# Redundant semaphore waits added through a small helper on the sync, gpsimd and vector streams of the attention and expert phases

A Trainium2 kernel in raw Bass, reviewed for correctness before it was run.

## The reference

~~~python
import numpy as np
import jax
import jax.numpy as jnp
def _softmax(x, axis=-1):
    return jax.nn.softmax(x, axis=axis)
def _gelu(x):
    return jax.nn.gelu(x, approximate=True)
def _silu(x):
    return jax.nn.silu(x)
def _sigmoid(x):
    return jax.nn.sigmoid(x)
def _layernorm(x, axis=-1, eps=1e-05):
    m = jnp.mean(x, axis=axis, keepdims=True)
    v = jnp.var(x, axis=axis, keepdims=True)
    return (x - m) / jnp.sqrt(v + eps)
def _scatter_add(tgt, idx, src, axis=0):
    return tgt.at[idx].add(src)
def _segment_sum(src, seg, n):
    return jax.ops.segment_sum(src, seg, n)
kernel_name = 'mk_prb_d1_jaxref_r4_d99979'
def setup_inputs(seed: int=0):
    np.random.seed(seed)
    _w = jnp.asarray
    def _L0_attn_setup():
        import math
        import jax, jax.numpy as jnp
        import numpy as np
        N_EMBD = 256
        N_HEAD = 16
        HEAD_DIM = N_EMBD // N_HEAD
        def alibi_slopes(n_heads):
            start = 2.0 ** (-2.0 ** (-(math.log2(n_heads) - 3)))
            return np.array([start * start ** i for i in range(n_heads)], dtype=np.float32)
        key = jax.random.key(seed)
        k1, k2, k3 = jax.random.split(key, 3)
        B, T, C = (2, 512, N_EMBD)
        x = jax.random.normal(k1, (B, T, C), dtype=jnp.float32)
        w_attn = jax.random.normal(k2, (3 * C, C), dtype=jnp.float32) * (1.0 / math.sqrt(C))
        w_proj = jax.random.normal(k3, (C, C), dtype=jnp.float32) * (1.0 / math.sqrt(C))
        return {'x': x, 'w_attn': w_attn, 'w_proj': w_proj}
    _L0_attn_in = _L0_attn_setup()
    def _L0_ffn_setup():
        import jax, jax.numpy as jnp
        import numpy as np
        K = 2
        CAP_FACTOR = 1.25
        key = jax.random.key(seed)
        ks = jax.random.split(key, 6)
        B, T, C, H, E = (8, 512, 256, 1024, 8)
        return {'x': jax.random.normal(ks[0], (B, T, C), dtype=jnp.float32), 'Wr': jax.random.normal(ks[1], (C, E), dtype=jnp.float32) * 0.02, 'W1': jax.random.normal(ks[2], (E, C, H), dtype=jnp.float32) * 0.02, 'b1': jax.random.normal(ks[3], (E, H), dtype=jnp.float32) * 0.02, 'W2': jax.random.normal(ks[4], (E, H, C), dtype=jnp.float32) * 0.02, 'b2': jax.random.normal(ks[5], (E, C), dtype=jnp.float32) * 0.02}
    _L0_ffn_in = _L0_ffn_setup()
    _d = {'L0_attn_x': _L0_attn_in['x'], 'L0_attn_w_attn': _L0_attn_in['w_attn'], 'L0_attn_w_proj': _L0_attn_in['w_proj'], 'L0_ffn_Wr': _L0_ffn_in['Wr'], 'L0_ffn_W1': _L0_ffn_in['W1'], 'L0_ffn_b1': _L0_ffn_in['b1'], 'L0_ffn_W2': _L0_ffn_in['W2'], 'L0_ffn_b2': _L0_ffn_in['b2']}
    _x0 = _d['L0_attn_x']
    _d['L0_attn_x'] = jax.random.normal(jax.random.fold_in(jax.random.key(seed), 1), (32, 512, 256), dtype=_x0.dtype)
    del _x0
    return _d
def reference(L0_attn_x, L0_attn_w_attn, L0_attn_w_proj, L0_ffn_Wr, L0_ffn_W1, L0_ffn_b1, L0_ffn_W2, L0_ffn_b2):
    def _L0_attn_ref(x, w_attn, w_proj):
        import math
        import jax, jax.numpy as jnp
        import numpy as np
        N_EMBD = 256
        N_HEAD = 16
        HEAD_DIM = N_EMBD // N_HEAD
        def alibi_slopes(n_heads):
            start = 2.0 ** (-2.0 ** (-(math.log2(n_heads) - 3)))
            return np.array([start * start ** i for i in range(n_heads)], dtype=np.float32)
        B, T, C = x.shape
        H, D = (N_HEAD, HEAD_DIM)
        qkv = x @ w_attn.T
        q, k, v = jnp.split(qkv, 3, axis=-1)
        q = q.reshape(B, T, H, D).transpose(0, 2, 1, 3)
        k = k.reshape(B, T, H, D).transpose(0, 2, 1, 3)
        v = v.reshape(B, T, H, D).transpose(0, 2, 1, 3)
        att = jnp.einsum('bhqd,bhkd->bhqk', q, k) * (1.0 / math.sqrt(D))
        pos = jnp.arange(T)
        rel = pos[None, :] - pos[:, None]
        slopes = jnp.asarray(alibi_slopes(H))[:, None, None]
        causal = rel <= 0
        bias = jnp.where(causal, slopes * rel, -jnp.inf)
        att = att + bias[None]
        att = jax.nn.softmax(att, axis=-1)
        y = jnp.einsum('bhqk,bhkd->bhqd', att, v)
        y = y.transpose(0, 2, 1, 3).reshape(B, T, C)
        return y @ w_proj.T
    def _L0_ffn_ref(x, Wr, W1, b1, W2, b2):
        import jax, jax.numpy as jnp
        import numpy as np
        K = 2
        CAP_FACTOR = 1.25
        B, T, C = x.shape
        E = Wr.shape[1]
        capacity = int(T / E * CAP_FACTOR)
        probs = jax.nn.softmax(x @ Wr, axis=-1)
        topk_probs, topk_experts = jax.lax.top_k(probs, K)
        S = T * K
        e_flat = topk_experts.reshape(B, S)
        p_flat = topk_probs.reshape(B, S)
        x_rep = jnp.repeat(x, K, axis=1)
        onehot = jax.nn.one_hot(e_flat, E, dtype=jnp.int32)
        pos_all = jnp.cumsum(onehot, axis=1) - onehot
        pos = jnp.take_along_axis(pos_all, e_flat[..., None], axis=-1)[..., 0]
        keep = pos < capacity
        pos_c = jnp.minimum(pos, capacity - 1)
        b_idx = jnp.broadcast_to(jnp.arange(B)[:, None], (B, S))
        buf = jnp.zeros((E, B, capacity, C), dtype=x.dtype)
        buf = buf.at[e_flat, b_idx, pos_c].add(x_rep * keep[..., None].astype(x.dtype))
        h = jax.nn.relu(jnp.einsum('ebnc,ech->ebnh', buf, W1) + b1[:, None, None, :])
        y = jnp.einsum('ebnh,ehc->ebnc', h, W2) + b2[:, None, None, :]
        y_tok = y[e_flat, b_idx, pos_c]
        y_tok = y_tok * keep[..., None].astype(x.dtype) * p_flat[..., None]
        out = y_tok.reshape(B, T, K, C).sum(axis=2)
        return out
    x = L0_attn_x
    xn = _layernorm(x, axis=-1)
    x = x + _L0_attn_ref(xn, L0_attn_w_attn, L0_attn_w_proj) + _L0_ffn_ref(xn, L0_ffn_Wr, L0_ffn_W1, L0_ffn_b1, L0_ffn_W2, L0_ffn_b2)
    return x
_drawn_inputs = setup_inputs
def setup_inputs(seed=0):
    import zlib
    import numpy as np
    out = dict(_drawn_inputs(seed))
    spreads = {}
    factors = {'L0_ffn_b1': 34.903, 'L0_ffn_b2': 8.0}
    for name, (base, spread) in spreads.items():
        noise = np.random.default_rng([zlib.crc32(name.encode()), seed]).standard_normal(out[name].shape)
        drawn = base * np.exp(spread * noise) if base else spread * noise
        out[name] = jnp.asarray(drawn.astype(out[name].dtype))
    for name, factor in factors.items():
        out[name] = (out[name] * factor).astype(out[name].dtype)
    return out
~~~

## The kernel before

This version passed the check below.

Parts that the change does not touch are left out, as marked.

~~~python
from contextlib import ExitStack
import concourse.bass as bass
from concourse import mybir
F32 = mybir.dt.float32
F16 = mybir.dt.float16
BF16 = mybir.dt.bfloat16
U32 = mybir.dt.uint32
I32 = mybir.dt.int32
ALU = mybir.AluOpType
ACT = mybir.ActivationFunctionType
AX = mybir.AxisListType
RMAX = bass.bass_isa.ReduceOp.max
P = 128
T, C = 512, 256
NT = T // P
NC = C // P
NH, HD = 16, 16
E, HF = 8, 1024
CAP = int(T / E * 1.25)
NM = HF // P
GB = 4
GS = GB * CAP
H_BANKS = 2
SLOTS = E * CAP
EPS = 1e-5
X_SCALE = 1024.0
ALIBI_UP = 32.0
ROW_UP = 32768.0
HPG = 4
NG = NH // HPG
HALF = NH // 2
P_OFF = {0: 0, 1: 512, 3: 896, 2: 1024}
P_LEN = 1280
SCORE_UNITS = ((0,), (1, 3), (2,))
NU = len(SCORE_UNITS)
ROW_ALIBI, ROW_MAX = 64, 96
K_MAXIMA, K_SCORES = 96, 98
BIG = 2.0 ** 100
(M_A, M_P, M_R, V_A, V_P, V_R, A_POW, P_POW, R_POW, A_INV, SQ, QS, KS, S2, S_INV, QROW, Y_SC, ACC_DIV, ACC_SC,
 R_DIV, R_INV, M_1, M_2, M_B, V_1, V_2, V_B, W1_POW, W2_POW, H_POW, UP_DIV, UP_INV, UP_SC, DOWN_DIV, DOWN_SC,
 BOUND) = range(36)
def first_batch(b):
    return isinstance(b, int) and b == 0
class Count:
    def __init__(self, before):
        self.before, self.n = before, 0
    def next(self):
        self.n += 1
        return self.before + self.n
def attention_phase(nc, top, x, waT, wpT, wr, c_mask, c_kbias, c_ident, c_maskT, xhl_dram, acc_dram, qk_dram,
                    logits, scales):
    NB = x.shape[0]
    x_v = x.rearrange("b (j p) c -> b p j c", p=P)
    with ExitStack() as ctx:
        def sb(name, shape, dt):
            return ctx.enter_context(nc.sbuf_tensor(name, shape, dt))
        def ps(name, shape, dt):
            return ctx.enter_context(nc.psum_tensor(name, shape, dt))
        def sem(name):
            return top.enter_context(nc.semaphore(name))
        def sc(n, lo=0, hi=P):
            return scales[lo:hi, n:n + 1]
        wa32 = sb("wa32", [P, NC, 3 * C], F32)
        wp32 = sb("wp32", [P, NC, C], F32)
        wr32 = sb("wr32", [P, NC, E], F32)
        wa = sb("wa", [P, 2, NC, 3 * C], F16)
        wp = sb("wp", [P, 2, NC, C], F16)
        wrs = sb("wrs", [P, NC, 2, E], F16)
        mask_q = sb("mask_q", [P, T], F32)
        ident = sb("ident", [P, P], F16)
        identb = sb("identb", [P, P], BF16)
        mask_k = sb("mask_k", [P, P], BF16)
        xin = sb("xin", [P, NT, C], F32)
        stats = sb("stats", [P, NT, 6], F32)
        mv = sb("mv", [P, NT, 2], F32)
        rstd = sb("rstd", [P, 4, NT], F32)
        xs = sb("xs", [P, NT, C], F32)
        xhl = sb("xhl", [P, NT, 2, C], F16)
        xT = sb("xT", [P, 2, NC, T], F16)
        qk_rows = sb("qk_rows", [P, 2, 2, 2, T], F16)
        q_st = sb("q_st", [P, NH, T], F16)
        k_st = sb("k_st", [P, NH, T], F16)
        v_ones = sb("v_ones", [P, NT, NH, 2 * HD], F32)
        maxima = sb("maxima", [P, 2, HPG * NT], F32)
        c_hl = sb("c_hl", [P, 2, 2, HPG * NT], F16)
        c_rows = sb("c_rows", [2 * HPG * NT, 2, P], F16)
        probs = sb("probs", [P, 2, HPG, P_LEN], F32)
        y_sums = sb("y_sums", [P, 2, T], F32)
        y_in = sb("y_in", [P, 2, T], F32)
        r_in = sb("r_in", [P, 2, T], F32)
        y_nrm = sb("y_nrm", [P, 2, T], F32)
        y_hl = sb("y_hl", [P, 2, 2, T], F16)
        x_res = sb("x_res", [P, NT, C], F32)
        acc = sb("acc", [P, NT, C], F32)
        ps_max = ps("ps_max", [P, 2, T], F32)
        ps_st = ps("ps_st", [P, 2, T], F32)
        ps_y = ps("ps_y", [P, T], F32)
        ps_c = ps("ps_c", [P, T], F32)
        ps_m = ps("ps_m", [P, 2, T], F32)
        s_w = sem("s_w")
        s_amax = sem("s_amax")
        s_all = sem("s_all")
        s_sc = sem("s_sc")
        s_whi = sem("s_whi")
        s_fill = sem("s_fill")
# ... lines 106 to 185 left out
        x_landed = sem("x_landed")
        xs_made = sem("xs_made")
        ln_own = sem("ln_own")
        guess_made = sem("guess_made")
        root_made = sem("root_made")
        xhl_split = sem("xhl_split")
        xhl_stored = sem("xhl_stored")
        t_ready = sem("t_ready")
        xt_hi = sem("xt_hi")
        xt_lo = sem("xt_lo")
        r_ready = sem("r_ready")
        r_kept = sem("r_kept")
        qk_ready = sem("qk_ready")
        qk_hi = sem("qk_hi")
        qk_lo = sem("qk_lo")
        v_ready = sem("v_ready")
        v_kept = sem("v_kept")
        qk_stored = [sem(f"qk_stored{h}") for h in range(2)]
        qk_stacked = [sem(f"qk_stacked{h}") for h in range(2)]
        m_ready = sem("m_ready")
        m_done = sem("m_done")
        c_own = sem("c_own")
        c_turned = sem("c_turned")
        c_kept = sem("c_kept")
        c_in = [sem(f"c_in{g}") for g in range(NG)]
        st_ready = sem("st_ready")
        exp_done = sem("exp_done")
        pv_ready = sem("pv_ready")
        y_kept = sem("y_kept")
        y_moved = [sem(f"y_moved{n}") for n in range(2)]
        y_own = sem("y_own")
        y_split = sem("y_split")
        xr_landed = sem("xr_landed")
        p_ready = sem("p_ready")
        p_kept = sem("p_kept")
        acc_stored = sem("acc_stored")
        UNITS = NH * NT
        STU = NH * NU
        ROOT_STEPS = 16
        with nc.Block() as block:
            @block.sync
            def _(sp):
                def load_x(b):
                    sp.wait_ge(xs_made, b)
                    sp.dma_start(xin[:], x_v[b]).then_inc(x_landed, 16)
                def store_xhl(b):
                    sp.wait_ge(xhl_split, 2 * b + 2)
                    sp.dma_start(xhl_dram[b], xhl[:]).then_inc(xhl_stored, 16)
                def store_qk(b, h):
                    sp.wait_ge(qk_lo, 4 * b + 2 * h + 2)
                    sp.dma_start(qk_dram[b, h].rearrange("q l p t -> p q l t"), qk_rows[:, h]).then_inc(qk_stored[h], 16)
                def stack_qk(b, h):
                    if not first_batch(b):
                        sp.wait_ge(st_ready, STU * (b - 1) + (h + 1) * STU // 2)
                    sp.wait_ge(qk_stored[h], 16 * (b + 1))
                    hs = slice(h * HALF, (h + 1) * HALF)
                    for qk, stack, parts in ((0, q_st, (0, 1, 0)), (1, k_st, (0, 0, 1))):
                        for n, part in enumerate(parts):
                            sp.dma_start(stack[n * HD:(n + 1) * HD, hs, :],
                                         qk_dram[b, h, qk, part].rearrange("(h d) t -> d h t", d=HD)
                                         ).then_inc(qk_stacked[h], 16)
                def rows_c(b, g):
                    sp.wait_ge(c_kept, 4 * b + g + 1)
                    for part in range(2):
                        n = HPG * NT
                        sp.dma_start(q_st[ROW_MAX + part:ROW_MAX + part + 1, g * HPG:(g + 1) * HPG, :]
                                     .rearrange("o h (t q) -> o (h t) q", q=P),
                                     c_rows[part * n:(part + 1) * n, g % 2, :]).then_inc(c_in[g], 16)
                def move_y(b, g):
                    sp.wait_ge(y_kept, 4 * b + g + 1)
                    if not first_batch(b):
                        sp.wait_ge(y_own, 2 * (2 * (b - 1) + g // 2 + 1))
                    for j in range(HPG):
                        at = (g % 2 * HPG + j) * HD
                        for dst, off in ((y_in, 0), (r_in, HD)):
                            sp.dma_start(dst[at:at + HD, g // 2, :],
                                         y_sums[32 * j + off:32 * j + off + HD, g % 2, :]).then_inc(y_moved[g % 2], 16)
                def load_res(b):
                    if not first_batch(b):
                        sp.wait_ge(p_kept, 2 * b)
                    sp.dma_start(x_res[:], x_v[b]).then_inc(xr_landed, 16)
                def store_acc(b):
                    for n in range(2):
                        sp.wait_ge(p_kept, 2 * b + n + 1)
                        sp.dma_start(acc_dram[b, :, 2 * n:2 * n + 2], acc[:, 2 * n:2 * n + 2]).then_inc(acc_stored, 16)
                def turn(i, first=False, last=False):
                    if not last:
                        load_x(i + 1)
                    if not first:
                        move_y(i - 1, 3)
                        load_res(i - 1)
                    rows_c(i, 0)
                    if not last:
                        store_xhl(i + 1)
                    rows_c(i, 1)
                    if not first:
                        store_acc(i - 1)
                    if not last:
                        store_qk(i + 1, 0)
                    move_y(i, 0)
                    rows_c(i, 2)
                    if not last:
                        store_qk(i + 1, 1)
                        stack_qk(i + 1, 0)
                    rows_c(i, 3)
                    move_y(i, 1)
                    move_y(i, 2)
                    if not last:
                        stack_qk(i + 1, 1)
                sp.dma_start(xin[:], x_v[0]).then_inc(x_landed, 16)
                store_xhl(0)
                for h in range(2):
                    store_qk(0, h)
                    stack_qk(0, h)
                turn(0, first=True)
                with sp.Fori(1, NB - 1) as i:
                    turn(i)
                turn(NB - 1, last=True)
                move_y(NB - 1, 3)
                load_res(NB - 1)
                store_acc(NB - 1)
                sp.wait_ge(xhl_stored, 16 * NB)
                sp.wait_ge(acc_stored, 32 * NB)
            @block.gpsimd
            def _(pool):
                def split_x(b):
                    v, r, a, d = rstd[:, 0, :], rstd[:, 2, :], rstd[:, 1, :], rstd[:, 3, :]
                    own = Count(ROOT_STEPS * b)
                    pool.wait_ge(guess_made, b + 1)
                    for step in range(4):
                        up = X_SCALE if step == 3 else 1.0
                        pool.tensor_tensor(a, r, r, ALU.mult).then_inc(root_made, 1)
                        pool.wait_ge(root_made, own.next())
                        pool.tensor_tensor(d, a, v, ALU.mult).then_inc(root_made, 1)
                        pool.wait_ge(root_made, own.next())
                        pool.tensor_scalar(a, d, -0.5 * up, 1.5 * up, ALU.mult, ALU.add).then_inc(root_made, 1)
                        pool.wait_ge(root_made, own.next())
                        pool.tensor_tensor(r, a, r, ALU.mult).then_inc(root_made, 1)
                        pool.wait_ge(root_made, own.next())
                    assert own.n == ROOT_STEPS
                    pool.wait_ge(xs_made, b + 1)
                    if not first_batch(b):
                        pool.wait_ge(t_ready, 2 * b)
                        pool.wait_ge(xhl_stored, 16 * b)
                    pool.tensor_copy(xhl[:, :, 0, :], xs[:]).then_inc(xhl_split, 1)
                    pool.wait_ge(xhl_split, 2 * b + 1)
                    pool.tensor_tensor(xhl[:, :, 1, :], xs[:], xhl[:, :, 0, :], ALU.subtract).then_inc(xhl_split, 1)
                def split_y(b, n):
                    if not first_batch(b):
                        pool.wait_ge(p_ready, 2 * b)
                    pool.wait_ge(y_own, 4 * b + 2 * n + 2)
                    pool.tensor_copy(y_hl[:, 0, n], y_nrm[:, n]).then_inc(y_split, 1)
                    pool.wait_ge(y_split, 4 * b + 2 * n + 1)
                    pool.tensor_tensor(y_hl[:, 1, n], y_nrm[:, n], y_hl[:, 0, n], ALU.subtract).then_inc(y_split, 1)
                def turn(i, first=False, last=False):
                    if not first:
                        split_y(i - 1, 1)
                    if not last:
                        split_x(i + 1)
                    split_y(i, 0)
                split_x(0)
                turn(0, first=True)
                with pool.Fori(1, NB - 1) as i:
                    turn(i)
                turn(NB - 1, last=True)
                split_y(NB - 1, 1)
            @block.vector
            def _(dve):
                LN_STEPS = 2 * NT + 2
                def layer_norm(b):
                    own = Count(LN_STEPS * b)
                    dve.wait_ge(x_landed, 16 * (b + 1))
                    for j in range(NT):
                        dve.bn_stats(stats[:, j, :], xin[:, j, :]).then_inc(ln_own, 1)
                        own.next()
                    dve.wait_ge(ln_own, own.before + NT)
                    for j in range(NT):
                        dve.bn_aggr(mv[:, j, :], stats[:, j, :]).then_inc(ln_own, 1)
                        done = own.next()
                    dve.wait_ge(ln_own, done)
                    var = mv[:, :, 1]
                    r0, r1 = rstd[:, 0, :], rstd[:, 1, :]
                    dve.tensor_scalar(r0, var, EPS, None, ALU.add).then_inc(ln_own, 1)
                    dve.wait_ge(ln_own, own.next())
                    bits = r1.bitcast(U32)
                    dve.tensor_scalar(bits, r0.bitcast(U32), 1, None, ALU.logical_shift_right).then_inc(ln_own, 1)
                    dve.wait_ge(ln_own, own.next())
                    dve.tensor_scalar(rstd[:, 2, :].bitcast(I32), r1.bitcast(I32), -1.0, float(0x5F3759DF), ALU.mult, ALU.add
                                      ).then_inc(guess_made, 1)
                    assert own.n == LN_STEPS
                def scale_x(b):
                    dve.wait_ge(root_made, ROOT_STEPS * (b + 1))
                    if not first_batch(b):
                        dve.wait_ge(xhl_split, 2 * b)
                    for j in range(NT):
                        last = dve.tensor_scalar(xs[:, j, :], xin[:, j, :], mv[:, j, 0:1], rstd[:, 2, j:j + 1],
                                                 ALU.subtract, ALU.mult)
                    last.then_inc(xs_made, 1)
                def keep_xt(b):
                    dve.wait_ge(t_ready, 2 * b + 2)
                    dve.tensor_copy(xT[:, 1], ps_m[:, 1, :].bitcast(F16).rearrange("p (c t) -> p c t", c=NC)
                                    ).then_inc(xt_lo, 1)
                def keep_logits(b):
                    dve.wait_ge(r_ready, b + 1)
                    dve.tensor_reduce(logits[:, b], ps_m[:, 0, 0:NT * 2 * E].rearrange("p (j l e) -> p j e l", j=NT, l=2),
                                      AX.X, ALU.add).then_inc(r_kept, 1)
                def low_qk(b, n):
                    h, qk = n // 2, n % 2
                    dve.wait_ge(qk_hi, 4 * b + n + 1)
                    dve.scalar_tensor_tensor(qk_rows[:, h, qk, 1, :], ps_m[:, 1 - qk, :], sc(KS if qk else QS),
                                             qk_rows[:, h, qk, 0, :], ALU.mult, ALU.subtract).then_inc(qk_lo, 1)
                def maxima_of(b, g, j):
                    for qt in range(NT):
                        u = (g * HPG + j) * NT + qt
                        dve.wait_ge(m_ready, UNITS * b + u + 1)
                        n = (qt + 1) * P
                        dve.tensor_tensor_reduce(out=ps_max[:, u % 2, 0:n], in0=ps_max[:, u % 2, 0:n], in1=mask_q[:, T - n:T],
                                                 scale=1.0, scalar=-3e38, op0=ALU.add, op1=ALU.max,
                                                 accum_out=maxima[:, g % 2, j * NT + qt:j * NT + qt + 1]
                                                 ).then_inc(m_done, 1)
                def negate(b, g):
                    dve.wait_ge(m_done, UNITS * b + (g + 1) * HPG * NT)
                    if g >= 2 or not first_batch(b):
                        dve.wait_ge(c_turned, 4 * b + g - 1)
                    dve.tensor_scalar(c_hl[:, g % 2, 0], maxima[:, g % 2], -1.0 / ROW_UP, None, ALU.mult
                                      ).then_inc(c_own, 1)
                    dve.wait_ge(c_own, 2 * (4 * b + g) + 1)
                    dve.scalar_tensor_tensor(c_hl[:, g % 2, 1], maxima[:, g % 2], -1.0 / ROW_UP, c_hl[:, g % 2, 0],
                                             ALU.mult, ALU.subtract).then_inc(c_own, 1)
                def normalise(b, n):
                    for s in range(2):
                        dve.wait_ge(y_moved[s], 256 * b + 128 * (n + 1))
                    if not first_batch(b):
                        dve.wait_ge(y_split, 4 * (b - 1) + 2 * n + 2)
                    dve.reciprocal(r_in[:, n], r_in[:, n]).then_inc(y_own, 1)
                    dve.wait_ge(y_own, 4 * b + 2 * n + 1)
                    dve.scalar_tensor_tensor(y_nrm[:, n], y_in[:, n], sc(Y_SC), r_in[:, n], ALU.mult, ALU.mult
                                             ).then_inc(y_own, 1)
                def add_input(b, n):
                    if n == 0:
                        dve.wait_ge(xr_landed, 16 * (b + 1))
                        if not first_batch(b):
                            dve.wait_ge(acc_stored, 32 * b)
                    dve.wait_ge(p_ready, 2 * b + n + 1)
                    dve.scalar_tensor_tensor(acc[:, 2 * n:2 * n + 2], ps_m[:, 1 - n, :].rearrange("p (j c) -> p j c", c=C),
                                             sc(ACC_SC), x_res[:, 2 * n:2 * n + 2], ALU.mult, ALU.add
                                             ).then_inc(p_kept, 1)
                def turn(i, first=False, last=False):
                    prev = i - 1
                    for j in range(HPG):
                        maxima_of(i, 0, j)
                    negate(i, 0)
                    if not first:
                        normalise(prev, 1)
                    if not last:
                        layer_norm(i + 1)
                    for j in range(3):
                        maxima_of(i, 1, j)
                        if j == 0 and not last:
                            scale_x(i + 1)
                    if not last:
                        keep_xt(i + 1)
                    maxima_of(i, 1, 3)
                    negate(i, 1)
                    if not last:
                        keep_logits(i + 1)
                    for j in range(HPG):
                        maxima_of(i, 2, j)
                        if j < 2 and not first:
                            add_input(prev, j)
                        if j in (1, 2) and not last:
                            low_qk(i + 1, j - 1)
                    negate(i, 2)
                    for j in range(HPG):
                        maxima_of(i, 3, j)
                        if j in (0, 2) and not last:
                            low_qk(i + 1, 2 + j // 2)
# ... lines 463 to 478 left out
            def _(act):
# ... lines 480 to 515 left out
                def keep_y(b, g):
# ... lines 517 to 519 left out
                    elif not first_batch(b):
                        act.wait_ge(y_moved[g % 2], 256 * b)
                    act.activation(y_sums[:, g % 2, :], ps_y[:], ACT.Copy).then_inc(y_kept, 1)
                def turn(i, first=False, last=False):
                    keep_c(i, 0)
# ... lines 525 to 569 left out
            def _(pe):
# ... lines 571 to 622 left out
                def score_maxima(b, g, j):
# ... lines 624 to 626 left out
                    for qt in range(NT):
# ... lines 628 to 631 left out
                        pe.matmul(ps_max[:, u % 2, 0:n], q_st[0:K_MAXIMA, h, qt * P:n], k_st[0:K_MAXIMA, h, 0:n],
                                  start=True, stop=True).then_inc(m_ready, 1)
                def turn_c(b, g):
                    pe.wait_ge(c_own, 2 * (4 * b + g) + 2)
# ... lines 636 to 654 left out
                def weighted_sums(b, g):
# ... lines 656 to 658 left out
                    if g >= 1 or not first_batch(b):
                        pe.wait_ge(y_kept, 4 * b + g)
                    for kt in range(NT):
                        for j in range(HPG):
# ... lines 663 to 719 left out
def routing_phase(nc, top, w1, b1T, w2, b2, c_tri, c_erank, c_erow, c_brow, logits, scales, pos_slot, weight, row_of,
                  w1s, w2s, b1s, b2b):
    NB = logits.shape[1]
    N = NB * NT
    with ExitStack() as ctx:
        def sb(name, shape, dt):
            return ctx.enter_context(nc.sbuf_tensor(name, shape, dt))
        def sem(name):
            return top.enter_context(nc.semaphore(name))
# ... lines 729 to 731 left out
        RING = 4
# ... lines 733 to 745 left out
        ps_pos = ctx.enter_context(nc.psum_tensor("ps_pos", [P, N * E], F32))
# ... lines 747 to 946 left out
def expert_phase(nc, top, c_iota, xhl_dram, acc_dram, y_dram, out, scales, spare, pos_slot, weight,
                 row_of, w1s, w2s, b1s, b2b):
    NB = pos_slot.shape[1]
    NQ = NB // GB
    assert NQ % 2 == 0
    out_v = out.rearrange("b (j p) c -> b p j c", p=P)
    TILES = ((0, P), (P, 2 * P), (2 * P, GS))
    NTI = len(TILES)
    MH = NM // 2
    with ExitStack() as ctx:
        def sb(name, shape, dt):
            return ctx.enter_context(nc.sbuf_tensor(name, shape, dt))
        def ps(name, shape, dt):
            return ctx.enter_context(nc.psum_tensor(name, shape, dt))
        def sem(name):
            return top.enter_context(nc.semaphore(name))
# ... lines 963 to 983 left out
        h_ready = sem("h_ready")
        relued = sem("relued")
        h_hi = sem("h_hi")
        h_lo = sem("h_lo")
# ... lines 988 to 993 left out
        acc_landed = sem("accb_landed")
        summed = sem("summed")
        out_stored = sem("out_stored")
        with nc.Block() as block:
            @block.sync
            def _(sp):
                def load_x(q, bb):
                    n = 4 * q + bb
                    if bb >= 2 or not first_batch(q):
                        sp.wait_ge(d_ready, 8 * (n - 1))
                    sp.dma_start(xg[:, bb % 2], xhl_dram[n]).then_inc(xg_landed[bb % 2], 16)
                def load_acc(q, bb):
                    n = 4 * q + bb
                    if bb or not first_batch(q):
                        sp.wait_ge(out_stored, 16 * n)
                    sp.dma_start(acc, acc_dram[n]).then_inc(acc_landed, 16)
                def store_y(q, odd, e):
                    if e == 0 and not first_batch(q):
                        sp.wait_ge(o_stored, NTI * E * 16 * q)
                    for t, (lo, hi) in enumerate(TILES):
                        sp.wait_ge(o_kept, NTI * (E * q + e) + t + 1)
                        sp.dma_start(y_dram[odd][e * GS + lo:e * GS + hi, :],
                                     yo[0:hi - lo, t]).then_inc(o_stored, 16)
                def store_out(q, bb):
                    sp.wait_ge(summed, 2 * (4 * q + bb + 1))
                    sp.dma_start(out_v[4 * q + bb], acc).then_inc(out_stored, 16)
                def turn(q, odd, first=False, last=False):
                    load_x(q, 2)
                    load_x(q, 3)
                    if not last:
                        load_x(q + 1, 0)
                        load_x(q + 1, 1)
                    if not first:
                        load_acc(q - 1, 0)
                    for e in range(1, E):
                        store_y(q, odd, e - 1)
                        if not first and e % 2 == 0:
                            store_out(q - 1, e // 2 - 1)
                            load_acc(q - 1, e // 2)
                    if not first:
                        store_out(q - 1, GB - 1)
                    store_y(q, odd, E - 1)
                sp.dma_start(iota[:], c_iota).then_inc(b_const, 16)
                load_x(0, 0)
                load_x(0, 1)
                turn(0, 0, first=True)
                if NQ > 2:
                    with sp.Fori(0, NQ // 2 - 1) as pair:
                        turn(2 * pair + 1, 1)
                        turn(2 * pair + 2, 0)
                turn(NQ - 1, 1, last=True)
                for bb in range(GB):
                    load_acc(NQ - 1, bb)
                    store_out(NQ - 1, bb)
                sp.wait_ge(out_stored, 16 * NB)
                sp.wait_ge(o_stored, NTI * E * 16 * NQ)
            @block.gpsimd
            def _(pool):
                def high_h(q, e):
                    for n in range(NM // 2):
                        k = NM // 2 * (E * q + e) + n
                        if n % 2 == 0 and (e or not first_batch(q)):
                            if n == 0:
                                pool.wait_ge(halves, E * q + e)
                            else:
                                pool.wait_ge(o_ready, NTI * (E * q + e))
                        pool.wait_ge(relued, 2 * k + 2)
                        at = n % 2 * 2
                        pool.tensor_copy(hs[:, n // 2, 0, at:at + 2], relu[:, at:at + 2]).then_inc(h_hi, 1)
                def gather(q, odd, n):
                    bb, k = n // 2, n % 2
                    if n == 0:
                        pool.wait_ge(o_stored, NTI * E * 16 * (q + 1))
                        pool.wait_ge(rows_made, q + 1)
                    if n or not first_batch(q):
                        pool.wait_ge(summed, 8 * q + n)
                    for j in range(NT):
                        pool.indirect_dma_start(yg[:, j], None, y_dram[odd],
                                                bass.IndirectOffsetOnAxis(ap=rows_q[:, k, bb, j:j + 1], axis=0)
                                                ).then_inc(yg_landed, 16)
                def turn(q, odd, first=False, last=False):
                    for e in range(E):
                        high_h(q, e)
                        if not first:
                            gather(q - 1, 1 - odd, e)
                turn(0, 0, first=True)
                if NQ > 2:
                    with pool.Fori(0, NQ // 2 - 1) as pair:
                        turn(2 * pair + 1, 1)
                        turn(2 * pair + 2, 0)
                turn(NQ - 1, 1, last=True)
                for n in range(2 * GB):
                    gather(NQ - 1, 1, n)
            @block.scalar
            def _(act):
                def keep_dispatched(q, bb):
                    for c in range(NC):
                        for half in range(2):
                            u = 8 * (4 * q + bb) + 4 * c + half
                            act.wait_ge(d_ready, u + 1)
                            act.activation(xb[:, 0, c, half * 4:half * 4 + 4, bb],
                                           ps_x[:, half, 0:SLOTS // 2].rearrange("p (e s) -> p e s", s=CAP), ACT.Copy
                                           ).then_inc(xb_hi, 1)
                def hidden(q, e):
                    for m in range(NM):
                        u = NM * (E * q + e) + m
                        if m % 2 == 0 and (m >= 4 or e or not first_batch(q)):
                            act.wait_ge(h_lo, NM // 2 * (E * q + e) + m // 2 - 1)
                        act.wait_ge(h_ready, u + 1)
                        act.activation(relu[:, m % 4], ps_h[:, (NM * e + m) % H_BANKS, 0:GS], ACT.Relu,
                                       bias=b1s[:, e, m:m + 1], scale=sc(UP_SC)).then_inc(relued, 1)
                def turn(q, odd, first=False, last=False):
                    for bb in range(GB):
                        keep_dispatched(q, bb)
                    for e in range(E):
                        hidden(q, e)
                turn(0, 0, first=True)
                if NQ > 2:
                    with act.Fori(0, NQ // 2 - 1) as pair:
                        turn(2 * pair + 1, 1)
                        turn(2 * pair + 2, 0)
                turn(NQ - 1, 1, last=True)
            @block.vector
            def _(dve):
                def keep_dispatched(q, bb):
                    for c in range(NC):
                        for half in range(2):
                            u = 8 * (4 * q + bb) + 4 * c + 2 + half
                            dve.wait_ge(d_ready, u + 1)
                            dve.tensor_copy(xb[:, 1, c, half * 4:half * 4 + 4, bb],
                                            ps_x[:, half, 0:SLOTS // 2].rearrange("p (e s) -> p e s", s=CAP)
                                            ).then_inc(xb_lo, 1)
                def fill_slots(q, bb):
                    n = 4 * q + bb
                    if bb >= 2 or not first_batch(q):
                        dve.wait_ge(d_ready, 8 * (n - 1))
                    for j in range(NT):
                        dve.tensor_tensor(place[:, bb % 2, j],
# ... lines 1132 to 1149 left out
                def add_term(q, n):
# ... lines 1151 to 1154 left out
                    else:
                        dve.wait_ge(summed, 8 * q + n)
                    dve.wait_ge(yg_landed, NT * 16 * (8 * q + n + 1))
                    for j in range(NT):
                        last = dve.scalar_tensor_tensor(acc[:, j], yg[:, j], weight[:, k, b, j:j + 1], acc[:, j],
                                                        ALU.mult, ALU.add)
                    last.then_inc(summed, 1)
                def rows_for(q):
                    dve.tensor_copy(rows_q[:], row_of[:, :, bass.ds(4 * q, GB)]).then_inc(rows_made, 1)
# ... lines 1164 to 1196 left out
            def _(pe):
# ... lines 1198 to 1215 left out
                def up(q, e, half):
# ... lines 1217 to 1219 left out
                    for m in range(half * MH, (half + 1) * MH):
                        u = NM * (E * q + e) + m
                        if m >= H_BANKS or e or not first_batch(q):
                            pe.wait_ge(relued, u - H_BANKS + 1)
                        terms = [(l, r, c) for c in range(NC) for l, r in ((0, 0), (1, 0), (0, 1))]
                        for n, (l, r, c) in enumerate(terms):
# ... lines 1226 to 1256 left out
def program(nc, x, waT, wpT, wr, w1, b1T, w2, b2, c_mask, c_kbias, c_ident, c_maskT, c_tri, c_erank, c_erow, c_brow,
            c_iota, out):
    NB = x.shape[0]
    xhl_dram = nc.dram_tensor("xhl_scratch", [NB, P, NT, 2, C], F16, kind="Internal").ap()
    acc_dram = nc.dram_tensor("acc_scratch", [NB, P, NT, C], F32, kind="Internal").ap()
    qk_dram = nc.dram_tensor("qk_scratch", [NB, 2, 2, 2, P, T], F16, kind="Internal").ap()
    y_dram = [nc.dram_tensor(f"y_scratch{n}", [E * GS, C], F32, kind="Internal").ap() for n in range(2)]
    with ExitStack() as top:
        def lasting(name, shape, dt):
            return top.enter_context(nc.sbuf_tensor(name, shape, dt))
# ... lines 1267 to 1282 left out
def constants(nb):
# ... lines 1284 to 1298 left out
    return {
# ... lines 1300 to 1304 left out
        "c_erank": np.tile(np.arange(E, 0, -1, dtype=np.float32), (P, 1)),
        "c_erow": np.tile(np.arange(E, dtype=np.float32) * GS, (P, 1)),
        "c_brow": np.tile(np.array([b % GB * CAP for b in range(nb)], np.float32), (P, 1)),
        "c_iota": np.tile(np.arange(CAP, dtype=np.float16), (P, 1)),
    }
def kernel(L0_attn_x, L0_attn_w_attn, L0_attn_w_proj, L0_ffn_Wr, L0_ffn_W1, L0_ffn_b1, L0_ffn_W2, L0_ffn_b2):
# ... lines 1311 to 1326 left out
    aps = {name: nc.dram_tensor(name, a.shape, mybir.dt.from_np(a.dtype), kind="ExternalInput").ap()
           for name, a in arrays.items()}
    out = nc.dram_tensor("out", x.shape, mybir.dt.from_np(x.dtype), kind="ExternalOutput").ap()
# ... lines 1330 to 1333 left out
~~~

## The change

The change adds a helper, `met(eng, sem)`, that waits for a semaphore to be at least 1. It is placed after existing waits on the same semaphore, ahead of the work those waits protect: the y moves, the Newton steps, the fp16 splits, the layer-norm aggregation, the row maxima, the hidden-layer split and the gathers. Each stronger wait should already cover the new one, so order, data and numerics are meant to stay as they were.

~~~diff
--- before.py
+++ after.py
@@ -40,8 +40,10 @@
  R_DIV, R_INV, M_1, M_2, M_B, V_1, V_2, V_B, W1_POW, W2_POW, H_POW, UP_DIV, UP_INV, UP_SC, DOWN_DIV, DOWN_SC,
  BOUND) = range(36)
 def first_batch(b):
     return isinstance(b, int) and b == 0
+def met(eng, sem):
+    eng.wait_ge(sem, 1)
 class Count:
     def __init__(self, before):
         self.before, self.n = before, 0
     def next(self):
@@ -252,8 +254,9 @@
                                      .rearrange("o h (t q) -> o (h t) q", q=P),
                                      c_rows[part * n:(part + 1) * n, g % 2, :]).then_inc(c_in[g], 16)
                 def move_y(b, g):
                     sp.wait_ge(y_kept, 4 * b + g + 1)
+                    met(sp, y_kept)
                     if not first_batch(b):
                         sp.wait_ge(y_own, 2 * (2 * (b - 1) + g // 2 + 1))
                     for j in range(HPG):
                         at = (g % 2 * HPG + j) * HD
@@ -317,8 +320,9 @@
                         pool.tensor_tensor(a, r, r, ALU.mult).then_inc(root_made, 1)
                         pool.wait_ge(root_made, own.next())
                         pool.tensor_tensor(d, a, v, ALU.mult).then_inc(root_made, 1)
                         pool.wait_ge(root_made, own.next())
+                        met(pool, root_made)
                         pool.tensor_scalar(a, d, -0.5 * up, 1.5 * up, ALU.mult, ALU.add).then_inc(root_made, 1)
                         pool.wait_ge(root_made, own.next())
                         pool.tensor_tensor(r, a, r, ALU.mult).then_inc(root_made, 1)
                         pool.wait_ge(root_made, own.next())
@@ -326,15 +330,17 @@
                     pool.wait_ge(xs_made, b + 1)
                     if not first_batch(b):
                         pool.wait_ge(t_ready, 2 * b)
                         pool.wait_ge(xhl_stored, 16 * b)
+                    met(pool, xs_made)
                     pool.tensor_copy(xhl[:, :, 0, :], xs[:]).then_inc(xhl_split, 1)
                     pool.wait_ge(xhl_split, 2 * b + 1)
                     pool.tensor_tensor(xhl[:, :, 1, :], xs[:], xhl[:, :, 0, :], ALU.subtract).then_inc(xhl_split, 1)
                 def split_y(b, n):
                     if not first_batch(b):
                         pool.wait_ge(p_ready, 2 * b)
                     pool.wait_ge(y_own, 4 * b + 2 * n + 2)
+                    met(pool, y_own)
                     pool.tensor_copy(y_hl[:, 0, n], y_nrm[:, n]).then_inc(y_split, 1)
                     pool.wait_ge(y_split, 4 * b + 2 * n + 1)
                     pool.tensor_tensor(y_hl[:, 1, n], y_nrm[:, n], y_hl[:, 0, n], ALU.subtract).then_inc(y_split, 1)
                 def turn(i, first=False, last=False):
@@ -358,8 +364,9 @@
                     for j in range(NT):
                         dve.bn_stats(stats[:, j, :], xin[:, j, :]).then_inc(ln_own, 1)
                         own.next()
                     dve.wait_ge(ln_own, own.before + NT)
+                    met(dve, ln_own)
                     for j in range(NT):
                         dve.bn_aggr(mv[:, j, :], stats[:, j, :]).then_inc(ln_own, 1)
                         done = own.next()
                     dve.wait_ge(ln_own, done)
@@ -397,8 +404,9 @@
                 def maxima_of(b, g, j):
                     for qt in range(NT):
                         u = (g * HPG + j) * NT + qt
                         dve.wait_ge(m_ready, UNITS * b + u + 1)
+                        met(dve, m_ready)
                         n = (qt + 1) * P
                         dve.tensor_tensor_reduce(out=ps_max[:, u % 2, 0:n], in0=ps_max[:, u % 2, 0:n], in1=mask_q[:, T - n:T],
                                                  scale=1.0, scalar=-3e38, op0=ALU.add, op1=ALU.max,
                                                  accum_out=maxima[:, g % 2, j * NT + qt:j * NT + qt + 1]
@@ -1057,8 +1065,9 @@
                                 pool.wait_ge(halves, E * q + e)
                             else:
                                 pool.wait_ge(o_ready, NTI * (E * q + e))
                         pool.wait_ge(relued, 2 * k + 2)
+                        met(pool, relued)
                         at = n % 2 * 2
                         pool.tensor_copy(hs[:, n // 2, 0, at:at + 2], relu[:, at:at + 2]).then_inc(h_hi, 1)
                 def gather(q, odd, n):
                     bb, k = n // 2, n % 2
@@ -1066,8 +1075,9 @@
                         pool.wait_ge(o_stored, NTI * E * 16 * (q + 1))
                         pool.wait_ge(rows_made, q + 1)
                     if n or not first_batch(q):
                         pool.wait_ge(summed, 8 * q + n)
+                        met(pool, summed)
                     for j in range(NT):
                         pool.indirect_dma_start(yg[:, j], None, y_dram[odd],
                                                 bass.IndirectOffsetOnAxis(ap=rows_q[:, k, bb, j:j + 1], axis=0)
                                                 ).then_inc(yg_landed, 16)
~~~

## The check

The check is the build for the chip, then a run in the instruction-level simulator with its race detector on. The run must end, and the outputs must be finite and agree with the reference within bounds. The ways it can end:

A. it passes
B. a data race: two accesses to the same memory (SBUF, PSUM or DRAM) that nothing orders, a PSUM bank conflict among them
C. a semaphore race: a wait that different increments can meet, or an increment or clear that is not ordered with a wait and can change what the wait sees
D. deadlock or hang: instructions wait on each other for ever, whether the build finds the cycle, the simulator stops, or the run times out
E. NaN or inf turns up in an output or on the way
F. wrong values: finite, but they differ from the reference by more than the check allows
G. a read of memory that was never written or still holds another tile's data, or an access out of bounds
H. the build refuses the kernel: no space, an operand or instruction that the hardware rules do not allow, or a check of the builder such as low-precision accumulation
I. the chip stops the program with an error

## The review, before the run

No buffer, shape, dtype, bank or increment changes. The only new instructions are waits for 1. A wait can only add ordering, so the question at each site is whether the wait before it always asks for at least 1. If it does, the new wait is free. If it can ask for 0, the new wait is a new dependency.

**Sites where the preceding threshold is always at least 1**
- `move_y`: `y_kept >= 4 * b + g + 1`, minimum 1. Safe.
- `split_x`, Newton step: follows `root_made >= own.next()`. `Count.next` returns at least `before + 1`, and here two increments have been waited for. Safe.
- `split_x`, later: `xs_made >= b + 1`. The waits on `t_ready` and `xhl_stored` lie between, but the count never falls. Safe.
- `split_y`: `y_own >= 4 * b + 2 * n + 2`, minimum 2. At the first loop trip `split_y(i - 1, 1)` has b = 0 at run time and asks for 4. Safe.
- `layer_norm`: `ln_own >= own.before + NT`, minimum 4. Safe.
- `maxima_of`: `m_ready >= UNITS * b + u + 1`, minimum 1. Safe.
- `high_h`: `relued >= 2 * k + 2`, minimum 2. Safe.

**The site in `gather`**

The existing code is `if n or not first_batch(q): pool.wait_ge(summed, 8 * q + n)`, and the new wait sits inside that branch. It is safe only if `8 * q + n` is never 0 there.

`first_batch` is `isinstance(b, int) and b == 0`, so it recognises batch 0 only when the index is a Python integer. A loop register that holds 0 is not recognised.

With 32 batches and `GB = 4`, `NQ` is 8, so the branch `if NQ > 2` is taken and `pool.Fori(0, NQ // 2 - 1)` runs with pair = 0, 1, 2. The peeled `turn(0, 0, first=True)` issues no gather. The first gather of the program is therefore in the loop: `turn(2 * pair + 1, 1)` calls `gather(q - 1, 1 - odd, e)` with e = 0.

There q is the expression `2 * pair`, not an int. `not first_batch(q)` is true and the guarded code is emitted. At pair = 0 the old wait is `summed >= 8 * 0 + 0 = 0`, which passes at once. The new wait is `summed >= 1`.

The only visible increment of `summed` is `last.then_inc(summed, 1)` in `add_term` on the vector engine. The waits `8 * q + n` in `gather` and `2 * (4 * q + bb + 1)` in `store_out` agree with one increment per term. `add_term(0, 0)` first waits for `yg_landed >= NT * 16 * 1 = 64`, and `yg_landed` is raised by the indirect DMAs that `gather(0, 0, 0)` issues after its waits.

So gpsimd waits for `summed` to reach 1, the vector engine waits for `yg_landed` to reach 64, and both counters are 0. The peeled turn cannot help, since it gathers nothing. The later `high_h` calls sit behind the blocked gather, so the other engines run out of work as well.

The zero-threshold wait is the kernel's normal way of handling a dynamic first trip. `move_y` does it with `y_own` and `normalise` with `y_split`, both of which reach 0 at b = 0. Those carry no `met` on that semaphore. Only `gather` does.

**Other outcomes**
- Data race: no wait is removed or moved, so all earlier ordering stands.
- Semaphore race: the semaphores have the same incrementing streams as before, and consecutive waits on one engine were already in use.
- Build: `wait_ge` with an immediate already occurs in the peeled turns.
- Values, NaN and bounds: no operand changed.
- The attention and routing phases should finish. The stop comes in the expert phase, at the first trip of the pair loop.

Least trusted place: `met(pool, summed)` in `gather`.

Chances: A 4%, B 1%, C 3%, D 89%, E 0.5%, F 0.5%, G 0.5%, H 1%, I 0.5%.

Forecast: D.

## The result

The version deadlocked.

~~~text
DeadlockException: Deadlock detected!
simulate(): machine quiescent with 18 timeline(s) still parked — deadlock:
  core 0 I-11603: parked on DeviceAcquire { device: Engine { engine: PE, component: WAIT_STAGE }, role: OTHER, parts: DeviceParts { mask: 65535, mode: 0 } }
  core 0 I-11603: parked on SemWait { wait: SyncWait { sync_type: semaphore, id: 181, ant_name: Some("relued"), wait_mode: sem_ge_reg, wait_value: None, wait_reg: Some("PE_tmp_11600") }, receive_overhead_ns: 29 }
  core 0 I-11604: parked on DeviceAcquire { device: Engine { engine: PE, component: WAIT_STAGE }, role: OTHER, parts: DeviceParts { mask: 65535, mode: 0 } }
  core 0 I-11605: parked on DeviceAcquire { device: Engine { engine: PE, component: WAIT_STAGE }, role: OTHER, parts: DeviceParts { mask: 65535, mode: 0 } }
  core 0 I-11606: parked on DeviceAcquire { device: Engine { engine: PE, component: WAIT_STAGE }, role: OTHER, parts: DeviceParts { mask: 65535, mode: 0 } }
  core 0 I-11607: parked on DeviceAcquire { device: Engine { engine: PE, component: WAIT_STAGE }, role: OTHER, parts: DeviceParts { mask: 65535, mode: 0 } }
  core 0 I-11608: parked on DeviceAcquire { device: Engine { engine: PE, component: WAIT_STAGE }, role: OTHER, parts: DeviceParts { mask: 65535, mode: 0 } }
  core 0 I-11610: parked on DeviceAcquire { device: Engine { engine: PE, component: WAIT_STAGE }, role: OTHER, parts: DeviceParts { mask: 65535, mode: 0 } }
  core 0 I-4627: parked on SemWait { wait: SyncWait { sync_type: semaphore, id: 185, ant_name: Some("o_kept"), wait_mode: sem_ge_reg, wait_value: None, wait_reg: Some("SP_tmp_4624") }, receive_overhead_ns: 0 }
  core 0 I-5282: parked on SemWait { wait: SyncWait { sync_type: semaphore, id: 191, ant_name: Some("summed"), wait_mode: sem_ge_imm, wait_value: Some(1), wait_reg: None }, receive_overhead_ns: 8 }
  core 0 I-6854: parked on SemWait { wait: SyncWait { sync_type: semaphore, id: 183, ant_name: Some("h_lo"), wait_mode: sem_ge_reg, wait_value: None, wait_reg: Some("Activation_tmp_6850") }, receive_overhead_ns: 4 }
  core 0 I-8199: parked on SemWait { wait: SyncWait { sync_type: semaphore, id: 182, ant_name: Some("h_hi"), wait_mode: sem_ge_reg, wait_value: None, wait_reg: Some("DVE_tmp_8196") }, receive_overhead_ns: 7 }
  core 0 I-8201: parked on DeviceAcquire { device: Engine { engine: DVE, component: WAIT_STAGE }, role: OTHER, parts: DeviceParts { mask: 65535, mode: 0 } }
  Core 0: PL waits for DVE, DVE waits for PL.
  The program has branches, so an instruction said to be still to come may never run.
[cut]
~~~

## The repair

A later version passed the same check. Against the failing version:

~~~diff
--- before.py
+++ after.py
@@ -35,20 +35,20 @@
 NU = len(SCORE_UNITS)
 ROW_ALIBI, ROW_MAX = 64, 96
 K_MAXIMA, K_SCORES = 96, 98
 BIG = 2.0 ** 100
 (M_A, M_P, M_R, V_A, V_P, V_R, A_POW, P_POW, R_POW, A_INV, SQ, QS, KS, S2, S_INV, QROW, Y_SC, ACC_DIV, ACC_SC,
  R_DIV, R_INV, M_1, M_2, M_B, V_1, V_2, V_B, W1_POW, W2_POW, H_POW, UP_DIV, UP_INV, UP_SC, DOWN_DIV, DOWN_SC,
  BOUND) = range(36)
 def first_batch(b):
     return isinstance(b, int) and b == 0
-def met(eng, sem):
-    eng.wait_ge(sem, 1)
+def apart(eng):
+    eng.nop(nofuse=True)
 class Count:
     def __init__(self, before):
         self.before, self.n = before, 0
     def next(self):
         self.n += 1
         return self.before + self.n
 def attention_phase(nc, top, x, waT, wpT, wr, c_mask, c_kbias, c_ident, c_maskT, xhl_dram, acc_dram, qk_dram,
                     logits, scales):
     NB = x.shape[0]
@@ -249,19 +249,19 @@
                 def rows_c(b, g):
                     sp.wait_ge(c_kept, 4 * b + g + 1)
                     for part in range(2):
                         n = HPG * NT
                         sp.dma_start(q_st[ROW_MAX + part:ROW_MAX + part + 1, g * HPG:(g + 1) * HPG, :]
                                      .rearrange("o h (t q) -> o (h t) q", q=P),
                                      c_rows[part * n:(part + 1) * n, g % 2, :]).then_inc(c_in[g], 16)
                 def move_y(b, g):
                     sp.wait_ge(y_kept, 4 * b + g + 1)
-                    met(sp, y_kept)
+                    apart(sp)
                     if not first_batch(b):
                         sp.wait_ge(y_own, 2 * (2 * (b - 1) + g // 2 + 1))
                     for j in range(HPG):
                         at = (g % 2 * HPG + j) * HD
                         for dst, off in ((y_in, 0), (r_in, HD)):
                             sp.dma_start(dst[at:at + HD, g // 2, :],
                                          y_sums[32 * j + off:32 * j + off + HD, g % 2, :]).then_inc(y_moved[g % 2], 16)
                 def load_res(b):
                     if not first_batch(b):
@@ -315,37 +315,37 @@
                     v, r, a, d = rstd[:, 0, :], rstd[:, 2, :], rstd[:, 1, :], rstd[:, 3, :]
                     own = Count(ROOT_STEPS * b)
                     pool.wait_ge(guess_made, b + 1)
                     for step in range(4):
                         up = X_SCALE if step == 3 else 1.0
                         pool.tensor_tensor(a, r, r, ALU.mult).then_inc(root_made, 1)
                         pool.wait_ge(root_made, own.next())
                         pool.tensor_tensor(d, a, v, ALU.mult).then_inc(root_made, 1)
                         pool.wait_ge(root_made, own.next())
-                        met(pool, root_made)
+                        apart(pool)
                         pool.tensor_scalar(a, d, -0.5 * up, 1.5 * up, ALU.mult, ALU.add).then_inc(root_made, 1)
                         pool.wait_ge(root_made, own.next())
                         pool.tensor_tensor(r, a, r, ALU.mult).then_inc(root_made, 1)
                         pool.wait_ge(root_made, own.next())
                     assert own.n == ROOT_STEPS
                     pool.wait_ge(xs_made, b + 1)
                     if not first_batch(b):
                         pool.wait_ge(t_ready, 2 * b)
                         pool.wait_ge(xhl_stored, 16 * b)
-                    met(pool, xs_made)
+                    apart(pool)
                     pool.tensor_copy(xhl[:, :, 0, :], xs[:]).then_inc(xhl_split, 1)
                     pool.wait_ge(xhl_split, 2 * b + 1)
                     pool.tensor_tensor(xhl[:, :, 1, :], xs[:], xhl[:, :, 0, :], ALU.subtract).then_inc(xhl_split, 1)
                 def split_y(b, n):
                     if not first_batch(b):
                         pool.wait_ge(p_ready, 2 * b)
                     pool.wait_ge(y_own, 4 * b + 2 * n + 2)
-                    met(pool, y_own)
+                    apart(pool)
                     pool.tensor_copy(y_hl[:, 0, n], y_nrm[:, n]).then_inc(y_split, 1)
                     pool.wait_ge(y_split, 4 * b + 2 * n + 1)
                     pool.tensor_tensor(y_hl[:, 1, n], y_nrm[:, n], y_hl[:, 0, n], ALU.subtract).then_inc(y_split, 1)
                 def turn(i, first=False, last=False):
                     if not first:
                         split_y(i - 1, 1)
                     if not last:
                         split_x(i + 1)
                     split_y(i, 0)
@@ -359,19 +359,19 @@
             def _(dve):
                 LN_STEPS = 2 * NT + 2
                 def layer_norm(b):
                     own = Count(LN_STEPS * b)
                     dve.wait_ge(x_landed, 16 * (b + 1))
                     for j in range(NT):
                         dve.bn_stats(stats[:, j, :], xin[:, j, :]).then_inc(ln_own, 1)
                         own.next()
                     dve.wait_ge(ln_own, own.before + NT)
-                    met(dve, ln_own)
+                    apart(dve)
                     for j in range(NT):
                         dve.bn_aggr(mv[:, j, :], stats[:, j, :]).then_inc(ln_own, 1)
                         done = own.next()
                     dve.wait_ge(ln_own, done)
                     var = mv[:, :, 1]
                     r0, r1 = rstd[:, 0, :], rstd[:, 1, :]
                     dve.tensor_scalar(r0, var, EPS, None, ALU.add).then_inc(ln_own, 1)
                     dve.wait_ge(ln_own, own.next())
                     bits = r1.bitcast(U32)
@@ -399,19 +399,19 @@
                 def low_qk(b, n):
                     h, qk = n // 2, n % 2
                     dve.wait_ge(qk_hi, 4 * b + n + 1)
                     dve.scalar_tensor_tensor(qk_rows[:, h, qk, 1, :], ps_m[:, 1 - qk, :], sc(KS if qk else QS),
                                              qk_rows[:, h, qk, 0, :], ALU.mult, ALU.subtract).then_inc(qk_lo, 1)
                 def maxima_of(b, g, j):
                     for qt in range(NT):
                         u = (g * HPG + j) * NT + qt
                         dve.wait_ge(m_ready, UNITS * b + u + 1)
-                        met(dve, m_ready)
+                        apart(dve)
                         n = (qt + 1) * P
                         dve.tensor_tensor_reduce(out=ps_max[:, u % 2, 0:n], in0=ps_max[:, u % 2, 0:n], in1=mask_q[:, T - n:T],
                                                  scale=1.0, scalar=-3e38, op0=ALU.add, op1=ALU.max,
                                                  accum_out=maxima[:, g % 2, j * NT + qt:j * NT + qt + 1]
                                                  ).then_inc(m_done, 1)
                 def negate(b, g):
                     dve.wait_ge(m_done, UNITS * b + (g + 1) * HPG * NT)
                     if g >= 2 or not first_batch(b):
                         dve.wait_ge(c_turned, 4 * b + g - 1)
@@ -1060,29 +1060,29 @@
                 def high_h(q, e):
                     for n in range(NM // 2):
                         k = NM // 2 * (E * q + e) + n
                         if n % 2 == 0 and (e or not first_batch(q)):
                             if n == 0:
                                 pool.wait_ge(halves, E * q + e)
                             else:
                                 pool.wait_ge(o_ready, NTI * (E * q + e))
                         pool.wait_ge(relued, 2 * k + 2)
-                        met(pool, relued)
+                        apart(pool)
                         at = n % 2 * 2
                         pool.tensor_copy(hs[:, n // 2, 0, at:at + 2], relu[:, at:at + 2]).then_inc(h_hi, 1)
                 def gather(q, odd, n):
                     bb, k = n // 2, n % 2
                     if n == 0:
                         pool.wait_ge(o_stored, NTI * E * 16 * (q + 1))
                         pool.wait_ge(rows_made, q + 1)
                     if n or not first_batch(q):
                         pool.wait_ge(summed, 8 * q + n)
-                        met(pool, summed)
+                        apart(pool)
                     for j in range(NT):
                         pool.indirect_dma_start(yg[:, j], None, y_dram[odd],
                                                 bass.IndirectOffsetOnAxis(ap=rows_q[:, k, bb, j:j + 1], axis=0)
                                                 ).then_inc(yg_landed, 16)
                 def turn(q, odd, first=False, last=False):
                     for e in range(E):
                         high_h(q, e)
                         if not first:
                             gather(q - 1, 1 - odd, e)
~~~

## Why

**The fault.** The line that causes it is `met(pool, summed)` in `gather`, which is `pool.wait_ge(summed, 1)`. It follows `pool.wait_ge(summed, 8 * q + n)`, under `if n or not first_batch(q):`. The new wait is redundant only where `8 * q + n` is at least 1.

**The arithmetic.** The input has 32 batches and `GB` is 4, so `NQ` is 8 and the pair loop is `pool.Fori(0, NQ // 2 - 1)`, three trips. The peeled `turn(0, 0, first=True)` skips every gather. The first gather of the program is therefore in the trip with pair = 0: `turn(2 * pair + 1, 1)` runs `high_h(q, 0)` and then `gather(q - 1, 1 - odd, 0)`.

Its first argument, the index of a group of `GB` batches, is an expression over the loop value. `first_batch` accepts only a Python `int`, so the guarded code is emitted. At run time the index is 0 and n is 0, so the old wait asks for 0 and passes. The new one asks for 1.

**Code order.** On gpsimd, `met` stands after the waits on `o_stored` and `rows_made`. It stands before the four indirect DMAs that raise `yg_landed`, and before `high_h` for e = 1. On the vector engine, `add_term` waits for `yg_landed >= NT * 16 * (8 * q + n + 1)`, which is 64 for the first term. Only after that does its `last.then_inc(summed, 1)` run, the only increment of `summed` printed.

So gpsimd needs an increment that follows DMAs it has not yet issued.

**The message.** I-5282 is parked on `summed` with `sem_ge_imm` and `Some(1)`, the form of `met`. Since 1 was not reached and every earlier gather would have needed it too, this is the first gather counted above.

The vector engine is parked on `h_hi`. Gpsimd had then raised `h_hi` 32 times in the peeled turn and 4 times in `high_h(1, 0)`. Its next increments lie behind the blocked gather. This agrees with "PL waits for DVE, DVE waits for PL". The waits on `h_lo`, `relued` and `o_kept` by the scalar engine, PE and sync fit as consequences. Even if `h_hi` were satisfied, `add_term` would still stop on `yg_landed`.

**The repair.** It replaces the helper `met` by `apart`, which issues `eng.nop(nofuse=True)`, at every site. Only the replacement in `gather` bears on the deadlock. A nop asks for no count, so the first gather goes on after the old wait for 0.

This is a cure and not a silencing. The old wait still orders each later gather behind the term before it, and the version before the change passed with that wait alone.

The other replaced sites have nothing to do with the failure. Their preceding waits ask for at least 1, and the failing run had passed all the attention-phase sites, since the sync, gpsimd and vector engines were parked in the expert phase.

Deleting `met(pool, summed)` alone should be enough (not run).

**Not settled.** The register thresholds are not printed, and the vector engine's turn in the expert phase is left out. So the exact `h_hi` count awaited cannot be read off. That wait must stand before the first `add_term` in the vector engine's stream, since no gather had been issued and that `add_term` could not have been passed. Nothing shows that the nops are needed for the check.

## On a chip

Yes, it should hang there too. The architecture page of the Trainium skill says that engines run their own streams and synchronise only through semaphores, and the skill's page "Debugging Trainium Hangs" lists an unsatisfiable set of semaphore waits as a usual cause of a kernel hang. The cycle follows from the code, but no chip run is shown.

## The review in hindsight

The review was right. The deciding step was to ask of each site whether the preceding threshold can be 0, and then to evaluate `8 * q + n` with the loop value 0 at run time instead of trusting the guard. It read `first_batch` as recognising only a Python integer and found that the peeled turn issues no gather.

One detail was stated more firmly than the code allowed. The review wrote "the vector engine waits for `yg_landed` to reach 64, and both counters are 0". The tool shows the vector engine parked on `h_hi`. The order of the vector engine's expert turn is in lines left out, so where that engine would stand could not be known.

A later remark of the review, "The later `high_h` calls sit behind the blocked gather", holds the edge on which the engine in fact stopped. The `yg_landed` dependency remains a true second closing of the cycle, so the forecast did not depend on the slip.

## What to carry to other kernels

Before calling an added wait redundant, compute the smallest threshold of the wait it follows, over every peeled turn and every loop trip. A threshold formula that yields 0 on the first trip lets that trip through, and a following wait for 1 can take the passage away. A guard that tests for a Python integer does not exclude a loop value that is 0 at run time. Then look whether the awaited increment comes after work that the waiting engine itself has still to issue.
